# A change to a kernel

A Trainium2 kernel in raw Bass. Each change is traced through the code before it is run; then its result is given, and at the end why.

## The inputs

From the reference program:

~~~python
kernel_name = 'mk_cond_resid_d4_seqx_r4_7bdc89'
~~~

The reference program's inputs, by name, type and shape:

~~~text
x: float32 [128, 64, 1024]
itok_B_8_3872: int32 [128]
itok_B_3_7: int32 [128]
itok_B_4_50: int32 [128]
itok_B_0_31: int32 [128]
L0_cond_log_dt: float32 [64]
L0_cond_C: float32 [64, 64, 2]
L0_cond_log_A_real: float32 [64, 64]
L0_cond_A_imag: float32 [64, 64]
L0_cond_D: float32 [64]
L1_cond_A: float32 [8, 1024, 16]
L1_cond_B: float32 [8, 16, 1024]
L2_cond_A: float32 [64, 1024, 16]
L2_cond_B: float32 [64, 16, 1024]
L3_cond_weights: float32 [32, 64, 64]
L3_cond_biases: float32 [32, 1, 64]
~~~

## The kernel

This version passes the check below. Parts that the changes do not touch are left out, as marked.

~~~python
from contextlib import ExitStack
import concourse.bass as bass
from concourse import mybir
F32 = mybir.dt.float32
F16 = mybir.dt.float16
I32 = mybir.dt.int32
U8 = mybir.dt.uint8
ALU = mybir.AluOpType
ACT = mybir.ActivationFunctionType
P = 128
B = 128
H = 64
L = 1024
J = L // P
N = 64
R = 16
N1, N2, NS = 8, 64, 32
Q = B // 2
G = 1 + N2 * R // P
TC = 32
KPAD = L + P
HALF, QUARTER = L // 2, L // 4
TW, DW = L - QUARTER, QUARTER + P
CH = H // 2
A_SCALE = 64.0
GROW = N1 * R * N2
U = 4
# ... lines 28 to 36 left out
def storage(nc, ctx):
    m = Storage()
    def sb(name, shape, dt):
        return ctx.enter_context(nc.sbuf_tensor(name, shape, dt))
    m.k_rows = nc.dram_tensor("k_rows", (H, 2, KPAD), F16).ap()
    m.d_rows = nc.dram_tensor("d_rows", (H, 2, L), F16).ap()
    m.x1_rows = nc.dram_tensor("x1_rows", (B, H, L), F32).ap()
    m.a_rows = nc.dram_tensor("a_rows", (2 * (N1 + N2) * R, L), F16).ap()
    m.g_rows = nc.dram_tensor("g_rows", (GROW + R, R), F32).ap()
    m.xt = sb("xt", [P, U, L], F32)
    m.toep = sb("toep", [P, U, 2, TW], F16)
    m.diff = sb("diff", [P, U, 2, 2, DW], F16)
    m.common = sb("common", [P, QUARTER], F32)
    m.xS = sb("xS", [P, 2, 2, P], F32)
    m.xSh = sb("xSh", [P, 2, 2, P], F16)
    m.xSl = sb("xSl", [P, 2, 2, P], F16)
    m.xTh = sb("xTh", [P, 2, J, P], F16)
    m.xTl = sb("xTl", [P, 2, J, P], F16)
    m.bt = sb("bt", [P, N1 + N2, 2, J, R], F16)
    m.iwh = sb("iwh", [P, Q, P], F16)
    m.iwl = sb("iwl", [P, Q, P], F16)
    m.g_pairs = sb("g_pairs", [64, Q, 2, R], F32)
    m.own = sb("own", [P, 2, H], F32)
    m.own_g = sb("own_g", [64, 2, R], F32)
    m.mask = sb("mask", [P, L], U8)
    m.ident = sb("ident", [P, P], F32)
    m.eye2 = sb("eye2", [P, H], F32)
    m.x1h = sb("x1h", [P, U, L], F16)
    m.x1l = sb("x1l", [P, U, L], F16)
    m.bsel = sb("bsel", [P, 2, 4, 2, J, R], F16)
    m.asel = sb("asel", [P, U, L], F16)
    m.outt = sb("outt", [P, 2, L], F32)
    m.ids = sb("ids", [P, 4, B], I32)
    m.sel_ids = sb("sel_ids", [1, Q, 2, 2], I32)
# ... lines 71 to 87 stand in the diff
    m.khl = sb("khl", [P, 2, CH * TC], F16)
    m.ps = ctx.enter_context(nc.psum_tensor("ps", [P, 8, 512], F32))
    def sem(name):
        return ctx.enter_context(nc.semaphore(name))
    m.x_loaded = [sem(f"x_loaded{u}") for u in range(XU)]
    m.toep_loaded = [sem(f"toep_loaded{u}") for u in range(U)]
    m.k_rest_stored = sem("k_rest_stored")
# ... lines 95 to 99 left out
    m.turned = m.ps[:, 0:2, :].rearrange("p s (j n) -> p (s j) n", n=P)
# ... lines 101 to 107 left out
def natural_b(m):
    return m.bsel[:].rearrange("p a b c d e -> p (a b c d e)").bitcast(F32)
def transposed_a(m):
    return m.asel[:, 0:2, :], m.asel[:, 2:4, :].rearrange("p s (j n) -> p s j n", j=J)
def by_adapter(turned):
    return turned.rearrange("p j (a r) -> p a j r", r=R)
def group_rows(m):
    return m.a_rows.rearrange("(s n) t -> n s t", s=2)
def load_toeplitz(m, sp, h, u):
    row = h * (2 * KPAD)
    sp.dma_start(m.toep[:, u, :, :], bass.AP(m.k_rows.tensor, row + QUARTER, [[1, P], [KPAD, 2], [1, TW]])).then_inc(m.toep_loaded[u], 16)
    sp.dma_start(m.diff[:, u, :, :, :],
                 bass.AP(m.d_rows.tensor, h * (2 * L), [[1, P], [HALF, 4], [1, DW]])).then_inc(m.toep_loaded[u], 16)
def turn_x(nc, m, u):
    for j in range(J):
        last = nc.tensor.transpose(m.turned[:, j, :], x_slot(m, u)[:, j * P:(j + 1) * P], m.ident[:])
# ... lines 124 to 127 left out
def low_x(nc, m, dve, h, u):
    V = nc.vector
    dve.wait_ge(m.xTh_ready, h + 1)
    V.tensor_tensor(m.xTl[:, u % 2, :, :], m.turned, m.xTh[:, u % 2, :, :], ALU.subtract).then_inc(m.xTl_ready, 1)
    both, high = m.xS[:, u % 2, :, :], m.xSh[:, u % 2, :, :]
    dve.wait_ge(m.second_copied, h + 1)
    V.tensor_tensor(both, m.turned[:, 0:2, :], both, ALU.add).then_inc(m.xS_step, 1)
    dve.wait_ge(m.xS_step, 2 * h + 1)
    V.tensor_copy(high, both).then_inc(m.xS_step, 1)
    dve.wait_ge(m.xS_step, 2 * h + 2)
    V.tensor_tensor(m.xSl[:, u % 2, :, :], both, high, ALU.subtract).then_inc(m.xS_ready, 1)
def load_x1(m, sp, p, u):
    sp.dma_start(m.xt[:, u, :], m.x1_rows.rearrange("b c t -> (b c) t")[bass.ds(p * P, P), :]).then_inc(m.x1_loaded[u], 16)
def setup_stage(nc, m, x, lens, id1, id2, id3, log_dt, C, log_A_real, A_imag, D, A1, B1, bias):
    ps, ident = m.ps, m.ident
    V, S, PE = nc.vector, nc.scalar, nc.tensor
    with ExitStack() as ctx:
        def sb(name, shape, dt):
            return ctx.enter_context(nc.sbuf_tensor(name, shape, dt))
        def sem(name):
            return ctx.enter_context(nc.semaphore(name))
# ... lines 149 to 182 left out
        at, a1c = transposed_a(m)
# ... lines 184 to 216 left out
        with nc.Block() as block:
            @block.sync
            def _(sp):
# ... lines 220 to 229 left out
                for n, v in enumerate((lens, id1, id2, id3)):
                    sp.dma_start(m.ids[:, n, :], v.rearrange("(o b) -> o b", o=1).broadcast_to([P, B])).then_inc(ids_loaded, 16)
# ... lines 232 to 236 left out
                sp.dma_start(m.g_rows[GROW:GROW + R, :], ident[0:R, 0:R]).then_inc(m.g_stored, 16)
# ... lines 238 to 254 left out
            def _(gp):
# ... lines 256 to 267 left out
                for dst, s in ((decay_v, 0), (decay_u, 1)):
                    gp.tensor_tensor(over_h(dst), par[:, 0, :].unsqueeze(2).broadcast_to([P, H, TC]),
                                     step[:, s, :].unsqueeze(1).broadcast_to([P, H, TC]), ALU.mult).then_inc(products, 1)
# ... lines 271 to 274 left out
            def _(act):
# ... lines 276 to 279 left out
                S.activation(m.bt[:, 0:N1, 0, :, :], by_adapter(blocks(2)), ACT.Copy).then_inc(b_high, 1)
                act.wait_ge(a_turned, 1)
                S.activation(at[:, 0, :].rearrange("p (t k) -> p t k", k=J),
                             blocks(4).rearrange("p k t -> p t k"), ACT.Copy, scale=A_SCALE).then_inc(a_high, 1)
# ... lines 284 to 301 left out
                S.activation(a1c[:, 0, :, :], blocks(2), ACT.Copy, scale=A_SCALE).then_inc(a1_high, 1)
            @block.tensor
            def _(pe):
# ... lines 305 to 341 left out
            def _(dve):
# ... lines 343 to 385 left out
                V.tensor_tensor(t(9), t(6), t(8), ALU.subtract).then_inc(angle_ready, 1)
# ... lines 387 to 416 left out
                dve.sem_inc(packed_ready, 1)
                dve.wait_ge(packed_turned, 1)
                V.tensor_copy(par[:], ps[:, 7, 0:4 * H].rearrange("p (n h) -> p n h", n=4)).then_inc(par_ready, 1)
# ... lines 420 to 425 left out
                V.scalar_tensor_tensor(turns_u, cos_u, MAGIC, turns_u, ALU.subtract, ALU.subtract).then_inc(turns_u_ready, 1)
# ... lines 427 to 437 left out
                for half in range(2):
                    hs = slice(half * H // 2, (half + 1) * H // 2)
                    cut = slice(half * H // 2 * TC, (half + 1) * H // 2 * TC)
# ... lines 441 to 454 left out
                    dve.sem_inc(uv_ready, 1)
                def complete_k(q):
# ... lines 457 to 459 left out
                    V.tensor_tensor(k0, k0, k0add[rows, :], ALU.add).then_inc(k_ready, 1)
                def k_low(q):
                    rows = slice(64 * q, 64 * q + 64)
                    dve.wait_ge(k_high, q + 1)
                    V.tensor_tensor(khl[rows, 1, :], k_out[rows, :], khl[rows, 0, :], ALU.subtract).then_inc(khl_ready, 1)
                complete_k(0)
                dve.wait_ge(b_high, 1)
                V.tensor_tensor(m.bt[:, 0:N1, 1, :, :], by_adapter(blocks(2)), m.bt[:, 0:N1, 0, :, :], ALU.subtract).then_inc(b_low, 1)
# ... lines 468 to 471 left out
                V.scalar_tensor_tensor(at[:, 1, :].rearrange("p (t k) -> p t k", k=J), turned, A_SCALE,
                                       at[:, 0, :].rearrange("p (t k) -> p t k", k=J), ALU.mult, ALU.subtract).then_inc(a_low, 1)
# ... lines 474 to 477 left out
                V.scalar_tensor_tensor(a1c[:, 1, :, :], blocks(2), A_SCALE, a1c[:, 0, :, :], ALU.mult, ALU.subtract).then_inc(a1_low, 1)
                dve.wait_ge(ids_loaded, 80)
                step_of(V.tensor_copy(idf[:], m.ids[:]))
# ... lines 481 to 488 left out
                link(V.tensor_copy(m.bias_t[:], ps[:, 4, 0:Q]))
                dve.wait_ge(a1_low, 1)
                dve.wait_ge(b_low, 1)
def channel_stage(nc, m, x, W, A2, B2):
    ps, ident = m.ps, m.ident
    V, S, PE, GP = nc.vector, nc.scalar, nc.tensor, nc.gpsimd
    TURNS = H // XU
    GROUPED = (G - 1) // 2
    PAIR_TURNS = Q // U
    with ExitStack() as ctx:
        def sem(name):
            return ctx.enter_context(nc.semaphore(name))
        tmp = ctx.enter_context(nc.sbuf_tensor("tmp", [P, 2, Q], F32))
        cols = ctx.enter_context(nc.sbuf_tensor("row_cols", [P, 10], F32))
        row_step, rows_ready = sem("row_step"), sem("rows_ready")
        x1_stored = [sem(f"x1_stored{u}") for u in range(XU)]
        low_done = sem("low_done")
        conv_done = sem("conv_done")
# ... lines 507 to 517 stand in the diff
        w_low = sem("w_low")
        g_kept = sem("g_kept")
        b_loaded, a_loaded, a_ordered = sem("b_loaded"), sem("a_loaded"), sem("a_ordered")
        b_turned, a_turned = sem("b_turned"), sem("a_turned")
        b_high, b_low, a_high, a_low = sem("b_high"), sem("b_low"), sem("a_high"), sem("a_low")
        g_done = sem("g_done")
        g_out_ready = sem("g_out_ready")
        nat_b = natural_b(m)
        nat_a = m.outt[:, 0, :]
        by_k = m.outt[:, 1, :]
        at, a1c = transposed_a(m)
        g_out = m.g_out[:]
        conv_low = ps[:, 4, :]
        def conv_high(h2):
            return ps[:, 5 + h2, :]
        conv_common = ps[:, 7, 0:QUARTER]
        group_turned = ps[:, 2:4, :].rearrange("p s (j n) -> p (s j) n", n=P)
        group_g = ps[:, 2, 0:P]
        def turns(eng, body):
            body(0, first=True)
            with eng.Fori(1, GROUPED) as i:
                body(i, group=True, next_group=True)
            body(GROUPED, group=True)
            with eng.Fori(GROUPED + 1, TURNS - 1) as i:
                body(i)
            body(TURNS - 1, last=True)
        with nc.Block() as block:
            @block.sync
            def _(sp):
                def load_x(h, u):
                    sp.dma_start(x_slot(m, u), x[:, bass.ds(h, 1), :].rearrange("b o t -> b (o t)")).then_inc(m.x_loaded[u], 16)
                def body(i, first=False, last=False, group=False, next_group=False):
                    if first:
                        for h in range(3, XU - 1):
                            load_x(h, h)
                    for u in range(XU):
                        h = i * XU + u
                        if not (last and u > U):
                            if not (first and u == 0):
                                sp.wait_ge(conv_done, h)
                            load_toeplitz(m, sp, h + 3, (u + 3) % U)
                        if first and u == 0:
                            load_group(1)
                        if group and u % U == 2:
                            g = 2 * i - 1 + u // U
                            if next_group or u < U:
                                sp.wait_ge(b_turned, g)
                                sp.wait_ge(a_ordered, g)
                                load_group(g + 1)
                        if not (last and u):
                            v = (u + XU - 1) % XU
                            if not (first and u == 0):
                                sp.wait_ge(x1_stored[v], 16 * (i + (1 if u else 0)))
                            load_x(h + XU - 1, v)
                        if first and u == U - 1:
                            sp.wait_ge(m.k_rest_stored, 64)
                        if group and u % U == U - 1:
                            g = 2 * i - 1 + u // U
                            sp.wait_ge(g_out_ready, g + 1)
                            rows = m.g_rows[0:GROW, :].rearrange("(n a) r -> n a r", n=P)
                            sp.dma_start(rows[:, bass.ds((g - 1) * 8, 8), :], g_out.rearrange("p (a r) -> p a r", r=R)).then_inc(m.g_stored, 16)
                            sp.dma_start(group_rows(m)[bass.ds(g * P, P), :, :], at).then_inc(m.a_stored, 16)
                def load_group(g):
                    sp.dma_start(nat_b, B2.rearrange("a r t -> (a r) t")[bass.ds((g - 1) * P, P), :]).then_inc(b_loaded, 16)
                    sp.dma_start(nat_a.rearrange("p (a n) -> p a n", a=8),
                                 A2.rearrange("a (p k) r -> p a (k r)", k=J)[:, bass.ds((g - 1) * 8, 8), :]).then_inc(a_loaded, 16)
                turns(sp, body)
                sp.wait_ge(m.a_stored, 16 * G)
                for u in range(XU):
                    sp.wait_ge(x1_stored[u], 16 * (TURNS + (1 if u == XU - 1 else 0)))
                for p in range(3):
                    load_x1(m, sp, p, p)
# ... lines 590 to 649 stand in the diff
                    act.wait_ge(low_ready, h + 1)
                    act.wait_ge(x1_ready, h + 1)
                    act.dma_start(m.x1_rows[:, bass.ds(h, 1), :].rearrange("b o t -> b (o t)"), x_slot(m, u)).then_inc(x1_stored[u], 16)
                def body(i, first=False, last=False, group=False, next_group=False):
                    for u in range(XU):
                        h = i * XU + u
                        g = 2 * i - 1 + u // U
                        if not (first and u == 0):
                            act.wait_ge(m.xT_done, h + 1)
                            if not (first and u < 2):
                                act.wait_ge(conv_done, h - 1)
                            high_x(nc, m, u)
                        if not (first and u < 2):
                            store_x1(h - 2, (u - 2) % XU)
                        if group and u % U == 0:
                            act.wait_ge(a_loaded, 16 * g)
                            S.activation(by_k.rearrange("p (k a r) -> p k a r", k=J, a=8),
                                         nat_a.rearrange("p (a k r) -> p k a r", a=8, k=J), ACT.Copy).then_inc(a_ordered, 1)
                        if group and u % U == 1:
                            act.wait_ge(b_turned, g)
                            S.activation(m.bt[:, bass.ds(g * 8, 8), 0, :, :], by_adapter(group_turned), ACT.Copy).then_inc(b_high, 1)
                        if group and u % U == 2:
                            act.wait_ge(a_turned, g)
                            act.wait_ge(m.a_stored, 16 * g)
                            S.activation(at[:, 0, :].rearrange("p (t k) -> p t k", k=J),
                                         group_turned.rearrange("p k t -> p t k"), ACT.Copy, scale=A_SCALE).then_inc(a_high, 1)
                        if group and u % U == 3:
                            act.wait_ge(g_done, g)
                            act.wait_ge(m.g_stored, 16 * g)
                            S.activation(g_out, group_g, ACT.Copy, scale=1 / A_SCALE).then_inc(g_out_ready, 1)
                act.sem_inc(g_out_ready, 1)
                turns(act, body)
                store_x1(H - 2, XU - 2)
                for half, ready in enumerate((low_ready, x1_ready)):
                    act.wait_ge(ready, H)
                    cut = slice(half * HALF, (half + 1) * HALF)
                    act.dma_start(m.x1_rows[:, H - 1, cut], x_slot(m, XU - 1)[:, cut]).then_inc(x1_stored[XU - 1], 16)
            @block.vector
            def _(dve):
                def selection_rows():
# ... lines 690 to 733 left out
                    dve.sem_inc(rows_ready, 1)
                def body(i, first=False, last=False, group=False, next_group=False):
                    for u in range(XU):
                        h = i * XU + u
                        g = 2 * i - 1 + u // U
                        xt = x_slot(m, u)
                        if not (last and u == XU - 1):
                            low_x(nc, m, dve, h + 1, u + 1)
                        dve.wait_ge(low_done, h + 1)
                        dve.sem_inc(held, 1)
                        V.copy_predicated(xt[:, 0:HALF], m.mask[:, 0:HALF], conv_low[:, ::-1]).then_inc(low_ready, 1)
                        dve.wait_ge(conv_done, h + 1)
                        V.tensor_copy(m.common[:], conv_common).then_inc(common_added, 1)
                        dve.wait_ge(common_added, 2 * h + 1)
                        high = conv_high(u % 2)
                        V.tensor_tensor(high.rearrange("p (q n) -> p q n", q=2), high.rearrange("p (q n) -> p q n", q=2),
                                        m.common[:].unsqueeze(1).broadcast_to([P, 2, QUARTER]), ALU.add).then_inc(common_added, 1)
                        dve.wait_ge(common_added, 2 * h + 2)
                        dve.sem_inc(held, 1)
                        V.copy_predicated(xt[:, HALF:L], m.mask[:, HALF:L], high[:, ::-1]).then_inc(x1_ready, 1)
                        if group and u % U == 0:
                            dve.wait_ge(b_high, g)
                            cut = bass.ds(g * 8, 8)
                            V.tensor_tensor(m.bt[:, cut, 1, :, :], by_adapter(group_turned), m.bt[:, cut, 0, :, :], ALU.subtract).then_inc(b_low, 1)
                        if group and u % U == 1:
                            dve.wait_ge(a_high, g)
                            V.scalar_tensor_tensor(at[:, 1, :].rearrange("p (t k) -> p t k", k=J), group_turned.rearrange("p k t -> p t k"), A_SCALE,
                                                   at[:, 0, :].rearrange("p (t k) -> p t k", k=J), ALU.mult, ALU.subtract).then_inc(a_low, 1)
# ... lines 762 to 764 left out
            def _(pe):
# ... lines 766 to 770 left out
                def convolve(i, u, early):
# ... lines 772 to 790 left out
                    high = conv_high(u % 2)
# ... lines 792 to 811 left out
                def turn_a(g):
                    pe.wait_ge(a_ordered, g)
                    pe.wait_ge(b_low, g)
                    for k in range(J):
                        last = PE.transpose(group_turned[:, k, :], by_k[:, k * P:(k + 1) * P], ident[:])
                    last.then_inc(a_turned, 1)
                def join(g):
                    pe.wait_ge(a_low, g)
                    for j in range(J):
                        for k, (a, b) in enumerate(((0, 0), (0, 1), (1, 0))):
                            last = PE.matmul(group_g, a1c[:, a, j, :], m.bt[:, bass.ds(g * 8, 8), b, j, :],
                                             start=(j == 0 and k == 0), stop=(j == J - 1 and k == 2))
                    last.then_inc(g_done, 1)
                def body(i, first=False, last=False, group=False, next_group=False):
                    for u in range(XU):
                        if not (last and u == XU - 1):
                            turn(i, u + 1)
                        convolve(i, u, first and u < 2)
                        if group and u % U < 3:
                            (turn_b, turn_a, join)[u % U](2 * i - 1 + u // U)
                turns(pe, body)
def pair_stage(nc, m, out):
    ps, ident = m.ps, m.ident
    V, S, PE, GP = nc.vector, nc.scalar, nc.tensor, nc.gpsimd
    TURNS = Q // U
    with ExitStack() as ctx:
        def sem(name):
            return ctx.enter_context(nc.semaphore(name))
# ... lines 840 to 846 stand in the diff
        turned_done, z_done, qt_done, mq_done, o_done = (sem(n) for n in ("turned_done", "z_done", "qt_done", "mq_done", "o_done"))
        x1Th_ready, x1Tl_ready = sem("x1Th_ready"), sem("x1Tl_ready")
        x1h_ready, x1l_ready = sem("x1h_ready"), sem("x1l_ready")
        zh_ready, zl_ready, qt_ready, qh_ready, ql_ready = (sem(n) for n in ("zh_ready", "zl_ready", "qt_ready", "qh_ready", "ql_ready"))
# ... lines 851 to 857 stand in the diff
            body(0, True, False)
            with eng.Fori(1, TURNS - 1) as i:
                body(i, False, False)
            body(TURNS - 1, False, True)
        with nc.Block() as block:
            @block.sync
            def _(sp):
                def store(p, u):
                    sp.wait_ge(out_ready, p + 1)
                    sp.dma_start(out_dst[bass.ds(p * P, P), :], m.outt[:, u % 2, :]).then_inc(out_stored[u % 2], 16)
                def body(i, first, last):
                    for u in range(U):
                        p = i * U + u
                        if not (last and u):
                            if not (first and u == 0):
                                sp.wait_ge(x1l_ready, p)
                            load_x1(m, sp, p + 3, (u + 3) % U)
                        if not (first and u < 2):
                            store(p - 2, u)
                turns(sp, body)
                store(Q - 2, 0)
                store(Q - 1, 1)
                for u in range(2):
# ... lines 881 to 911 stand in the diff
                    act.wait_ge(turned_done, p + 1)
                    if u >= 2:
                        act.wait_ge(z_done, p - 1)
                    S.activation(m.xTh[:, u % 2, :, :], psT, ACT.Copy).then_inc(x1Th_ready, 1)
                def high(p, u, count):
                    act.wait_ge(m.x1_loaded[u % U], count)
                    S.activation(m.x1h[:, u % U, :], m.xt[:, u % U, :], ACT.Copy).then_inc(x1h_ready, 1)
                def body(i, first, last):
                    for u in range(U):
                        p = i * U + u
                        if not (first and u < 2):
                            act.wait_ge(o_done, p - 1)
                            if not (first and u < 4):
                                act.wait_ge(out_stored[u % 2], 16 * (2 * i + u // 2 - 1))
                            S.activation(m.outt[:, u % 2, :], ps[:, 2 + 2 * (u % 2):4 + 2 * (u % 2), :].rearrange("p s n -> p (s n)"),
                                         ACT.Identity, bias=m.bias_t[:, bass.ds(p - 2, 1)]).then_inc(out_ready, 1)
                        if not (first and u == 0):
                            high_q(p - 1, u - 1)
                        if not (last and u == 3):
                            high_turned(p + 1, (u + 1 if first else 2 + (u + 1) % 2))
                            high(p + 1, u + 1, 16 * (i + 1 + (u + 1) // U))
                def high_q(p, u):
                    act.wait_ge(mq_done, p + 1)
                    S.activation(m.qh[:, u % 2, :], psM, ACT.Copy).then_inc(qh_ready, 1)
                high_turned(0, 0)
                high(0, 0, 16)
                turns(act, body)
                high_q(Q - 1, 1)
                for u in range(2):
                    act.wait_ge(o_done, Q - 1 + u)
                    act.wait_ge(out_stored[u], 16 * (Q // 2 - 1))
                    S.activation(m.outt[:, u, :], ps[:, 2 + 2 * u:4 + 2 * u, :].rearrange("p s n -> p (s n)"),
                                 ACT.Identity, bias=m.bias_t[:, Q - 2 + u:Q - 1 + u]).then_inc(out_ready, 1)
            @block.vector
            def _(dve):
# ... lines 947 to 976 stand in the diff
                            V.tensor_copy(m.qt[rows, part], psQ[rows, part]).then_inc(qt_ready, 1)
# ... lines 978 to 988 stand in the diff
            def _(pe):
                def turn(p, u, count):
                    pe.wait_ge(m.x1_loaded[u % U], count)
                    for j in range(J):
                        last = PE.transpose(psT[:, j, :], m.xt[:, u % U, j * P:(j + 1) * P], ident[:])
                    last.then_inc(turned_done, 1)
                def mix(p, u, bank, early):
# ... lines 996 to 999 left out
                    o = ps[:, 2 + 2 * (u % 2) + bank, :]
                    cut = slice(bank * 512, bank * 512 + 512)
                    for k, (w, xp) in enumerate(((m.iwh, m.x1h), (m.iwh, m.x1l), (m.iwl, m.x1h))):
                        PE.matmul(o, w[:, bass.ds(p, 1), :].rearrange("p o d -> p (o d)"), xp[:, u, cut], start=(k == 0), stop=False)
                def turn_q(p, u):
                    pe.wait_ge(qt_ready, 2 * p + 2)
                    pe.wait_ge(m_selected, 2 * p + 2)
                    PE.matmul(psM, m.mp[:, u % 2, :, :].rearrange("p c n -> p (c n)"), m.qt[:], start=True, stop=True).then_inc(mq_done, 1)
                def add_adapters(p, u, count):
                    pe.wait_ge(ql_ready, p + 1)
                    pe.wait_ge(a_gathered[u], count)
                    for bank in range(2):
# ... lines 1012 to 1018 stand in the diff
                        p = i * U + u
                        has_prev = not (first and u == 0)
                        pu = (u - 1) % U
                        pe.wait_ge(x1Tl_ready, p + 1)
                        if not (last and u == 3):
                            turn(p + 1, u + 1, 16 * (i + 1 + (u + 1) // U))
                        if has_prev:
                            turn_q(p - 1, pu)
                        pe.wait_ge(b_selected, 4 * p + 4)
                        for j in range(J):
                            for k, (xT, b) in enumerate(((m.xTh, 0), (m.xTh, 1), (m.xTl, 0))):
                                done = PE.matmul(psZ, xT[:, u % 2, j, :], m.bsel[:, u % 2, :, b, j, :],
                                                 start=(j == 0 and k == 0), stop=(j == J - 1 and k == 2))
                        done.then_inc(z_done, 1)
                        if has_prev:
                            mix(p - 1, pu, 0, first and u < 3)
                            mix(p - 1, pu, 1, False)
                        pe.wait_ge(zl_ready, p + 1)
                        if has_prev:
                            pe.wait_ge(ql_ready, p)
                        for k, (z, w) in enumerate(((m.zh, m.iwh), (m.zh, m.iwl), (m.zl, m.iwh))):
                            done = PE.matmul(psQ, z[:], w[:, bass.ds(p, 1), :].rearrange("p o d -> p (o d)"), start=(k == 0), stop=(k == 2))
                        done.then_inc(qt_done, 1)
                        if has_prev:
                            add_adapters(p - 1, pu, 16 * (i + 1) if u else 16 * i)
                turn(0, 0, 16)
                turns(pe, body)
                turn_q(Q - 1, 3)
# ... lines 1047 to 1072 left out
~~~

## The check

Each version is built for the chip and then run in the instruction-level simulator with its race detector on. The run must end, and the outputs must be finite and agree with the reference within bounds. A version can fail by a data race, a semaphore race, a deadlock, NaN or inf, wrong values, a read of memory that it has not written, or a refusal by the build. The simulator fills memory that was never written with NaN and refuses most reads of bytes that still belong to an earlier tile.

## Change 1, to the kernel above

~~~diff
--- before.py
+++ after.py
@@ -71,17 +71,16 @@
     m.idx_a = sb("idx_a", [P, Q], I32)
     m.idx_g = sb("idx_g", [P, Q], I32)
     m.idx_w = sb("idx_w", [P, Q], I32)
-    m.idx_now = sb("idx_now", [P, U, 2], I32)
     m.bias_t = sb("bias_t", [P, Q], F32)
-    m.zh = sb("zh", [P, 64], F16)
-    m.zl = sb("zl", [P, 64], F16)
-    m.qt = sb("qt", [64, P], F32)
-    m.mp = sb("mp", [64, 2, 2, 64], F32)
+    m.zh = sb("zh", [P, P], F16)
+    m.zl = sb("zl", [P, P], F16)
+    m.qt = sb("qt", [P, P], F32)
+    m.mp = sb("mp", [P, 2, 2, 64], F32)
     m.qh = sb("qh", [P, 2, P], F16)
-    m.ql = sb("ql", [64, 2, P], F16)
-    m.wnow = sb("wnow", [P, U, H], F32)
-    m.wboth = sb("wboth", [P, 2, P], F32)
-    m.gnow = sb("gnow", [64, U, R], F32)
+    m.ql = sb("ql", [P, 2, P], F16)
+    m.wnow = sb("wnow", [P, 2 * U, H], F32)
+    m.wboth = sb("wboth", [P, U, P], F32)
+    m.gnow = sb("gnow", [64, 2 * U, R], F32)
     m.idf = sb("idf", [P, 4, B], F32)
     m.g_out = sb("g_out", [P, P], F32)
     m.colf = sb("colf", [P, 4], F32)
@@ -507,11 +506,10 @@
         common_added = sem("common_added")
         low_ready = sem("low_ready")
         x1_ready = sem("x1_ready")
-        idx_copied = sem("idx_copied")
         held = sem("held")
         held_gather = sem("held_gather")
-        w_gathered = [sem(f"w_gathered{u}") for u in range(U)]
-        g_gathered = [sem(f"g_gathered{u}") for u in range(U)]
+        w_gathered = [sem(f"w_gathered{u}") for u in range(2 * U)]
+        g_gathered = [sem(f"g_gathered{u}") for u in range(2 * U)]
         w_both = sem("w_both")
         w_plus = sem("w_plus")
         w_high = sem("w_high")
@@ -590,60 +588,55 @@
             @block.gpsimd
             def _(gp):
                 w_src = W.rearrange("s c d -> (s c) d")
-                def gather_w(q, v):
-                    GP.tensor_copy(m.idx_now[:, v, 0:1], m.idx_w[:, bass.ds(q, 1)]).then_inc(idx_copied, 1)
-                    gp.wait_ge(idx_copied, q + 1)
+                def gather_w(q):
+                    v = q % (2 * U)
                     gp.sem_inc(held_gather, 1)
                     gp.indirect_dma_start(m.wnow[:, v, :], None, w_src,
-                                          bass.IndirectOffsetOnAxis(ap=m.idx_now[:, v, 0:1], axis=0)).then_inc(w_gathered[v], 16)
-                def keep_w(i, first=False, last=False):
-                    for u in range(U):
-                        q = i * U + u
-                        if not (last and u):
-                            if not (first and u == 0):
-                                gp.wait_ge(w_both, q)
-                            gather_w(q + 3, (u + 3) % U)
-                        gp.wait_ge(w_gathered[u], 16 * (i + 1))
-                        GP.tensor_tensor(m.wnow[:, u, :], m.wnow[:, u, :], m.eye2[:], ALU.add).then_inc(w_plus, 1)
-                        gp.wait_ge(w_plus, q + 1)
-                        both = m.wboth[:, u % 2, :]
-                        GP.tensor_tensor(both.rearrange("p (b d) -> p b d", b=2), m.wnow[:, u:u + 1, :].broadcast_to([P, 2, H]),
-                                         m.own[:], ALU.mult).then_inc(w_both, 1)
-                        gp.wait_ge(w_both, q + 1)
-                        high = m.iwh[:, bass.ds(q, 1), :].rearrange("p o d -> p (o d)")
-                        GP.tensor_copy(high, both).then_inc(w_high, 1)
-                        gp.wait_ge(w_high, q + 1)
-                        GP.tensor_tensor(m.iwl[:, bass.ds(q, 1), :].rearrange("p o d -> p (o d)"), both, high,
-                                         ALU.subtract).then_inc(w_low, 1)
-                def gather_g(q, v):
-                    GP.tensor_copy(m.idx_now[:, v, 1:2], m.idx_g[:, bass.ds(q, 1)]).then_inc(idx_copied, 1)
-                    gp.wait_ge(idx_copied, Q + q + 1)
+                                          bass.IndirectOffsetOnAxis(ap=m.idx_w[:, q:q + 1], axis=0)).then_inc(w_gathered[v], 16)
+                def keep_w(k):
+                    slots = slice(U * (k % 2), U * (k % 2) + U)
+                    pairs = slice(U * k, U * k + U)
+                    for v in range(U * (k % 2), U * (k % 2) + U):
+                        gp.wait_ge(w_gathered[v], 16 * (k // 2 + 1))
+                    GP.tensor_tensor(m.wnow[:, slots, :], m.wnow[:, slots, :],
+                                     m.eye2[:].unsqueeze(1).broadcast_to([P, U, H]), ALU.add).then_inc(w_plus, 1)
+                    gp.wait_ge(w_plus, k + 1)
+                    if k:
+                        gp.wait_ge(w_low, k)
+                    GP.tensor_tensor(m.wboth[:].rearrange("p q (b d) -> p q b d", b=2),
+                                     m.wnow[:, slots, :].unsqueeze(2).broadcast_to([P, U, 2, H]),
+                                     m.own[:].unsqueeze(1).broadcast_to([P, U, 2, H]), ALU.mult).then_inc(w_both, 1)
+                    gp.wait_ge(w_both, k + 1)
+                    GP.tensor_copy(m.iwh[:, pairs, :], m.wboth[:]).then_inc(w_high, 1)
+                    gp.wait_ge(w_high, k + 1)
+                    GP.tensor_tensor(m.iwl[:, pairs, :], m.wboth[:], m.iwh[:, pairs, :], ALU.subtract).then_inc(w_low, 1)
+                def gather_g(q):
+                    v = q % (2 * U)
                     gp.sem_inc(held_gather, 1)
                     gp.indirect_dma_start(m.gnow[:, v, :], None, m.g_rows,
-                                          bass.IndirectOffsetOnAxis(ap=m.idx_now[0:64, v, 1:2], axis=0)).then_inc(g_gathered[v], 16)
-                def keep_g(i, first=False, last=False):
-                    for u in range(U):
-                        q = i * U + u
-                        if not (last and u):
-                            if not (first and u == 0):
-                                gp.wait_ge(g_kept, q)
-                            gather_g(q + 3, (u + 3) % U)
-                        gp.wait_ge(g_gathered[u], 16 * (i + 1))
-                        GP.tensor_tensor(m.g_pairs[:, bass.ds(q, 1), :, :].rearrange("p o b r -> p (o b) r"),
-                                         m.gnow[:, u:u + 1, :].broadcast_to([64, 2, R]), m.own_g[:], ALU.mult).then_inc(g_kept, 1)
-                def all_pairs(gather, keep):
-                    for q in range(3):
-                        gather(q, q)
-                    keep(0, first=True)
-                    with gp.Fori(1, PAIR_TURNS - 1) as i:
-                        keep(i)
-                    keep(PAIR_TURNS - 1, last=True)
+                                          bass.IndirectOffsetOnAxis(ap=m.idx_g[0:64, q:q + 1], axis=0)).then_inc(g_gathered[v], 16)
+                def keep_g(k):
+                    slots = slice(U * (k % 2), U * (k % 2) + U)
+                    for v in range(U * (k % 2), U * (k % 2) + U):
+                        gp.wait_ge(g_gathered[v], 16 * (k // 2 + 1))
+                    GP.tensor_tensor(m.g_pairs[:, U * k:U * k + U, :, :], m.gnow[:, slots, :].unsqueeze(2).broadcast_to([64, U, 2, R]),
+                                     m.own_g[:].unsqueeze(1).broadcast_to([64, U, 2, R]), ALU.mult).then_inc(g_kept, 1)
+                def all_pairs(gather, keep, read):
+                    for q in range(U):
+                        gather(q)
+                    for k in range(PAIR_TURNS):
+                        if k < PAIR_TURNS - 1:
+                            if k:
+                                gp.wait_ge(read, k)
+                            for q in range(U * (k + 1), U * (k + 2)):
+                                gather(q)
+                        keep(k)
                 gp.wait_ge(rows_ready, 1)
-                all_pairs(gather_w, keep_w)
+                all_pairs(gather_w, keep_w, w_both)
                 gp.wait_ge(m.g_stored, 16 * G)
-                all_pairs(gather_g, keep_g)
-                gp.wait_ge(w_low, Q)
-                gp.wait_ge(g_kept, Q)
+                all_pairs(gather_g, keep_g, g_kept)
+                gp.wait_ge(w_low, PAIR_TURNS)
+                gp.wait_ge(g_kept, PAIR_TURNS)
             @block.scalar
             def _(act):
                 def store_x1(h, u):
@@ -840,7 +833,6 @@
         a_gathered = [sem(f"a_gathered{u}") for u in range(U)]
         out_stored = [sem(f"out_stored{u}") for u in range(2)]
         cleared = sem("cleared")
-        a_idx = sem("a_idx")
         held_gather = sem("held_gather")
         b_selected = sem("b_selected")
         m_selected = sem("m_selected")
@@ -851,7 +843,7 @@
         out_ready = sem("out_ready")
         psT = ps[:, 0:2, :].rearrange("p s (j n) -> p (s j) n", n=P)
         psZ = ps[:, 6, 0:64]
-        psQ = ps[0:64, 7, 0:P]
+        psQ = ps[:, 7, 0:P]
         psM = ps[:, 7, P:2 * P]
         out_dst = out.rearrange("b c t -> (b c) t")
         def turns(eng, body):
@@ -881,31 +873,51 @@
                     sp.wait_ge(out_stored[u], 16 * (Q // 2))
             @block.gpsimd
             def _(gp):
+                def load_ids(p):
+                    _, ids = nc.values_load_multi_w_load_instructions(
+                        m.sel_ids[:].rearrange("o q b l -> o (q b l)")[:, 4 * p:4 * p + 4 * U],
+                        engines=(mybir.EngineType.Pool,), min_val=0, max_val=N2 - 1,
+                        skip_runtime_bounds_check_because="an adapter's number is below the count of its table's adapters")
+                    return ids
+                def select(ids, u):
+                    for n in range(4):
+                        table = m.bt[:, N1:, :, :, :] if n % 2 else m.bt[:, 0:N2, :, :, :]
+                        GP.tensor_copy(m.bsel[:, u % 2, n, :, :, :].rearrange("p s j r -> p (s j r)"),
+                                       table[:, bass.ds(ids[n], 1), :, :, :].rearrange("p o s j r -> p (o s j r)")).then_inc(b_selected, 1)
+                def gather_a(p):
+                    gp.sem_inc(held_gather, 1)
+                    gp.indirect_dma_start(m.asel[:, p % U, :], None, m.a_rows,
+                                          bass.IndirectOffsetOnAxis(ap=m.idx_a[:, p:p + 1], axis=0)).then_inc(a_gathered[p % U], 16)
                 GP.memset(m.qt[:], 0.0).then_inc(cleared, 1)
                 GP.memset(m.mp[:], 0.0).then_inc(cleared, 1)
-                gp.wait_ge(cleared, 2)
+                GP.memset(m.zh[:], 0.0).then_inc(cleared, 1)
+                GP.memset(m.zl[:], 0.0).then_inc(cleared, 1)
+                gp.wait_ge(cleared, 4)
                 for slot in range(2):
                     for copy in range(2):
                         for b in range(2):
                             GP.tensor_copy(m.mp[32 * b:32 * b + 32, slot, copy, 32 * b:32 * b + R],
                                            ident[32 * b:32 * b + 32, 32 * b:32 * b + R]).then_inc(cleared, 1)
-                gp.wait_ge(cleared, 10)
-                def body(i, first, last):
-                    for u in range(U):
-                        p = i * U + u
-                        if not first:
-                            gp.wait_ge(o_done, p - U + 1)
-                        GP.tensor_copy(m.idx_now[:, u, 0:1], m.idx_a[:, bass.ds(p, 1)]).then_inc(a_idx, 1)
-                        gp.wait_ge(a_idx, p + 1)
-                        gp.sem_inc(held_gather, 1)
-                        gp.indirect_dma_start(m.asel[:, u, :], None, m.a_rows,
-                                              bass.IndirectOffsetOnAxis(ap=m.idx_now[:, u, 0:1], axis=0)).then_inc(a_gathered[u], 16)
-                        if not (first and u < 2):
-                            gp.wait_ge(mq_done, p - 1)
-                        for copy in range(2):
-                            GP.tensor_copy(m.mp[:, u % 2, copy, :].rearrange("p (b l r) -> p b l r", b=2, l=2)[:, :, 1, :],
-                                           m.g_pairs[:, bass.ds(p, 1), :, :].rearrange("p o b r -> p (o b) r")).then_inc(m_selected, 1)
-                turns(gp, body)
+                gp.wait_ge(cleared, 12)
+                ids = load_ids(0)
+                select(ids[0:4], 0)
+                for p in range(U):
+                    gather_a(p)
+                for p in range(Q):
+                    if p + 1 < Q:
+                        if (p + 1) % U == 0:
+                            ids = load_ids(p + 1)
+                        if p:
+                            gp.wait_ge(z_done, p)
+                        select(ids[4 * ((p + 1) % U):4 * ((p + 1) % U) + 4], p + 1)
+                    if p >= 2:
+                        gp.wait_ge(mq_done, p - 1)
+                    for copy in range(2):
+                        GP.tensor_copy(m.mp[0:64, p % 2, copy, :].rearrange("p (b l r) -> p b l r", b=2, l=2)[:, :, 1, :],
+                                       m.g_pairs[:, p, :, :]).then_inc(m_selected, 1)
+                    if 1 <= p <= Q - U:
+                        gp.wait_ge(o_done, p)
+                        gather_a(p + U - 1)
             @block.scalar
             def _(act):
                 def high_turned(p, u):
@@ -947,30 +959,15 @@
                 def low_turned(p, u):
                     dve.wait_ge(x1Th_ready, p + 1)
                     V.tensor_tensor(m.xTl[:, u % 2, :, :], psT, m.xTh[:, u % 2, :, :], ALU.subtract).then_inc(x1Tl_ready, 1)
-                def load_ids(p, pairs):
-                    _, ids = nc.values_load_multi_w_load_instructions(
-                        m.sel_ids[:].rearrange("o q b l -> o (q b l)")[:, bass.ds(4 * p, 4 * pairs)],
-                        engines=(mybir.EngineType.DVE,), min_val=0, max_val=N2 - 1,
-                        skip_runtime_bounds_check_because="an adapter's number is below the count of its table's adapters")
-                    return ids
-                def select(ids, u):
-                    for n in range(4):
-                        table = m.bt[:, N1:, :, :, :] if n % 2 else m.bt[:, 0:N2, :, :, :]
-                        V.tensor_copy(m.bsel[:, u % 2, n, :, :, :].rearrange("p s j r -> p (s j r)"),
-                                      table[:, bass.ds(ids[n], 1), :, :, :].rearrange("p o s j r -> p (o s j r)")).then_inc(b_selected, 1)
                 def body(i, first, last):
                     for u in range(U):
                         p = i * U + u
                         dve.wait_ge(z_done, p + 1)
-                        V.tensor_scalar(m.zh[:], psZ, 1 / A_SCALE, None, ALU.mult).then_inc(zh_ready, 1)
+                        V.tensor_scalar(m.zh[:, 0:64], psZ, 1 / A_SCALE, None, ALU.mult).then_inc(zh_ready, 1)
                         dve.wait_ge(zh_ready, p + 1)
-                        V.scalar_tensor_tensor(m.zl[:], psZ, 1 / A_SCALE, m.zh[:], ALU.mult, ALU.subtract).then_inc(zl_ready, 1)
+                        V.scalar_tensor_tensor(m.zl[:, 0:64], psZ, 1 / A_SCALE, m.zh[:, 0:64], ALU.mult, ALU.subtract).then_inc(zl_ready, 1)
                         if not (last and u == 3):
                             low_turned(p + 1, u + 1)
-                        if u == 0:
-                            ids = load_ids(p + 2, 2 if last else U)
-                        if not (last and u >= 2):
-                            select(ids[4 * u:4 * u + 4], u)
                         dve.wait_ge(qt_done, p + 1)
                         for b in range(2):
                             rows, part = slice(32 * b, 32 * b + 32), slice(64 * b, 64 * b + 64)
@@ -978,11 +975,8 @@
                         dve.wait_ge(x1h_ready, p + 1)
                         V.tensor_tensor(m.x1l[:, u, :], m.xt[:, u, :], m.x1h[:, u, :], ALU.subtract).then_inc(x1l_ready, 1)
                         dve.wait_ge(qh_ready, p + 1)
-                        V.tensor_tensor(m.ql[:, u % 2, :], psM[0:64, :], m.qh[0:64, u % 2, :], ALU.subtract).then_inc(ql_ready, 1)
-                dve.wait_ge(cleared, 10)
-                ids = load_ids(0, 2)
-                for p in range(2):
-                    select(ids[4 * p:4 * p + 4], p)
+                        V.tensor_tensor(m.ql[:, u % 2, :], psM, m.qh[:, u % 2, :], ALU.subtract).then_inc(ql_ready, 1)
+                dve.wait_ge(cleared, 12)
                 low_turned(0, 0)
                 turns(dve, body)
             @block.tensor
@@ -1012,7 +1006,7 @@
                         o = ps[:, 2 + 2 * (u % 2) + bank, :]
                         cut = slice(bank * 512, bank * 512 + 512)
                         PE.matmul(o, m.qh[:, u % 2, :], m.asel[:, u, cut], start=False, stop=False)
-                        last = PE.matmul(o, m.ql[:, u % 2, :], m.asel[0:64, u, cut], start=False, stop=True)
+                        last = PE.matmul(o, m.ql[:, u % 2, :], m.asel[:, u, cut], start=False, stop=True)
                     last.then_inc(o_done, 1)
                 def body(i, first, last):
                     for u in range(U):
~~~

### Trace

1. Hunks in order.
   - Storage: `idx_now` goes. `zh`, `zl` grow to 128 columns, `qt`, `mp`, `ql` to 128 partitions, `wnow` and `gnow` to 8 slots, `wboth` to 4.
   - Channel semaphores: `idx_copied` goes, and `w_gathered` and `g_gathered` become 8 each.
   - Channel gpsimd: the W and g gathers are unrolled with static columns of `idx_w` and `idx_g`, and the keeps take four pairs at once.
   - Pair semaphores: `a_idx` goes. `psQ` covers all partitions of bank 7.
   - Pair gpsimd: it takes over `load_ids` and `select`, clears `zh` and `zl`, and gathers `asel` from `idx_a`.
   - Pair vector: selection leaves, `zh[:, 0:64]` is written, `ql` covers 128 rows.
   - Pair tensor: the `ql` matmul contracts over 128 rows.

2. Space. Per partition: `zh` and `zl` +128 B each, `wnow` +1024, `wboth` +1024, `gnow` +256, `idx_now` −32, so +2528 B. The partition growth of `qt`, `mp` and `ql` costs nothing per partition. The setup temporaries are left out, so no total can be formed. The channel stage's net seven added semaphores are few against the 256 on the core, of which some are reserved.

3. W gathers, `U = 4`, `PAIR_TURNS = 16`. Pairs 0–3 go to slots 0–3 first. At k=0 pairs 4–7 go to slots 4–7 with no wait, and those slots are fresh. `keep_w(0)` waits `w_gathered[0..3] >= 16`. At k=1, `gp.wait_ge(read, k)` is `w_both >= 1`, then pairs 8–11 overwrite slots 0–3. The readers of those slots are the in-place add and the multiply of k=0; the multiply increments `w_both` and came after the wait on `w_plus`. At k=2 `w_both >= 2` frees slots 4–7, and `keep_w(2)` waits 16·(1+1)=32 on slots 0–3. At k=14 pairs 60–63 are gathered into slots 4–7. At k=15 the wait is 16·8=128: slots 4–7 have then had eight gathers. Each slot has its own semaphore, and its next gather is issued after the previous count was waited for. No shared-count race.

4. Can `wboth`, now one buffer for four pairs, be overwritten early? For k>0, `gp.wait_ge(w_low, k)` precedes the multiply. `w_low` k is the subtract that reads `wboth` for k−1, and it followed `w_high`. Both readers are finished. Writes to `iwh[:, pairs, :]` and `iwl` are disjoint for each k. The end waits, `w_low >= 16` and `g_kept >= 16`, equal the new counts.

5. Shapes. `wnow[:, slots, :]` is [128,4,64], and unsqueezed and broadcast it is [128,4,2,64]; `own` becomes the same; the output is `wboth` viewed as [128,4,2,64]. That is three free dimensions, and the kept `V.tensor_tensor(m.bt[:, cut, 1, :, :], by_adapter(group_turned), ...)` has a three-free-dimension operand that cannot be merged in the same instruction. For g: [64,4,2,16] on all three operands. All lie in SBUF, so the ban on GpSimd touching PSUM is not met.

6. Who writes the indices? The copies to `idx_now` came after `gp.wait_ge(rows_ready, 1)` and read `idx_w` and `idx_g`. The gathers now read the same columns after the same wait. `idx_a` is read in the next stage, after the channel block. The lines of `selection_rows` are left out, but these readers stand no earlier than the old ones. g rows still wait `m.g_stored, 16 * G`. For g, k=1 waits `g_kept >= 1` before slots 0–3 are refilled.

7. Clearing in the pair stage. Four memsets, `gp.wait_ge(cleared, 4)`, then 2·2·2=8 copies make 12. Both `gp` and `dve` wait for 12. `V.tensor_scalar(m.zh[:, 0:64], ...)` follows `dve.wait_ge(cleared, 12)`. PE reads all of `zh` and `zl` after `zl_ready`, which the vector engine gives after that wait, so columns 64–127 are zero and ordered. `qt` rows 64–127 are zero from the memset, and PE reads them after `qt_ready`. `mp` rows 64–127 are zero, ordered by `m_selected`.

8. Values. `psQ` rows 64–127 become products of zero weights, hence zero; `qt` copies only rows 0–63. `psM` contracts 64 extra rows of zero times zero. `ql` now has rows 64–127, multiplied by `asel` rows 64–127. `psM` has its two copies in rows 0–63 and 64–127, and `group_rows` holds both halves of A. The added term is low q times low A, a small term of the exact product. Nothing drifts from the reference.

9. Bank 7: `psQ` and `psM` now share all four quadrants. The Trainium skill, on PSUM, says that a `first_mm` matmul clears the bits of the bank in the quadrants written, and that two engines there at once collide. Does Q(p) meet a reader of `psM`? PE waits `ql_ready >= p` before Q(p). `ql` of p−1 is the last reader of that `psM`, and it waited `qh_ready`. Does `turn_q(p)` meet a reader of `psQ`? It waits `qt_ready >= 2p+2`, both copies. `psM` is a single start/stop matmul and the Q group of three is not interleaved with it, so cleared bits break no open sum. Closed.

10. Selection on gpsimd. Before the loop, pair 0 fills slot 0, giving `b_selected` 4. At p=0 pair 1 fills slot 1 without a wait: fresh, count 8. At p=1 `z_done >= 1` precedes pair 2 into slot 0, whose reader was Z(0). At p=30 `z_done >= 30` says Z(29) is done, and slot 31%2=1 was read by Z(29). At p=62 pair 63 makes 256. PE waits `4 * p + 4`, 256 for p=63. Ids reload at p+1=4, 8, …, 60; the last slice is 240..256 of 256 elements. Pair 61 takes `ids[4:8]`, as it should. In PE's Z the slot is `u % 2`, the parity of p.

11. `mp` and `asel`. `mp[..., p % 2]` waits `mq_done >= p-1`, thus `turn_q(p-2)` finished. `m_selected` reaches 2p+2. `gather_a(p + U - 1)` after `o_done >= p`: p=1 refills slot 0 once `add_adapters(0)` is done; p=60 gathers pair 63. Pair 4 is the second in slot 0, count 32. PE at p=5 waits 16·(1+1)=32. At u=0 with i=2 it asks 32 for slot 3, pair 7, which is the second gather. Agreement.

12. Is there a cycle? At p gpsimd waits `z_done` p, `mq_done` p−1 and `o_done` p. `o_done` p comes from `add_adapters(p-1)` in PE's body p, after `turn_q(p-1)` (needs `m_selected` 2p, given at gpsimd trip p−1), Z(p) (needs `b_selected` 4p+4, given at p−1), and `zl_ready`, `ql_ready` from the vector engine. ACT's `high_q(p-1)` follows `o_done >= p-1`. None needs a later gpsimd trip. Waiting for `mq_done` p−1 asks `turn_q(p-2)`, earlier in PE.

13. Did removing the selects from the vector engine drop an order? `zl(p)` before Z(p+1) is kept by `pe.wait_ge(zl_ready, p + 1)`. `xTl` is rewritten after `z_done >= p+1`. `ql` slots are guarded through `qh_ready`, since ACT waited `o_done`. None used `b_selected`.

14. Are the new Pool register loads a fault? Sixteen ids are live at a time, as in the old vector loop; but they are loaded 16 times in unrolled code. How the builder recycles registers is not shown, and the Trainium skill does not say. This remains an open risk of a refusal, not a finding. `bsel` and `asel` alias stage-two buffers, but SP waited `m.a_stored` 16·G, and the selection starts after the channel block.

15. No fault was reached. The riskiest new access is the write of `bsel` by gpsimd against PE's read, closed by `gp.wait_ge(z_done, p)` and `pe.wait_ge(b_selected, 4 * p + 4)`. Next comes the widened `psQ`, closed by the `ql_ready` wait. The remaining risk is the build: registers and the untotalled setup space. The forecast is a pass.

Verdict before the run: it passes the check (chance of passing: 80 in 100).

### Result

The version passed the check. It also gave the right result on a Trainium2 chip.

## Why change 1 passed

A near version failed with a data race:

~~~text
RaceCondition: Serialization hazard (Pool instruction with Q7 core 2 reading SBUF partitions 32-47 then Pool instruction with Q7 core 0 reading SBUF partitions 32-47): the earlier instruction completes at semaphore $219 >= 16 and engine Pool has only waited for $219 >= 0 when the current instruction issues; two Q7 cores both reading, or both writing, the same 16 SBUF partitions at the same time can corrupt data and hang the Pool engine (seen on trn2 hardware). Make the Pool engine wait for the earlier instruction's completion before it issues the current one.
Earlier instruction:
[cut]
~~~

From that version to this one:

~~~diff
--- before.py
+++ after.py
@@ -889,8 +889,4 @@
                     gp.indirect_dma_start(m.asel[:, p % U, :], None, m.a_rows,
                                           bass.IndirectOffsetOnAxis(ap=m.idx_a[:, p:p + 1], axis=0)).then_inc(a_gathered[p % U], 16)
-                ids = load_ids(0)
-                select(ids[0:4], 0)
-                for p in range(U):
-                    gather_a(p)
                 GP.memset(m.qt[:], 0.0).then_inc(cleared, 1)
                 GP.memset(m.mp[:], 0.0).then_inc(cleared, 1)
@@ -904,4 +900,8 @@
                                            ident[32 * b:32 * b + 32, 32 * b:32 * b + R]).then_inc(cleared, 1)
                 gp.wait_ge(cleared, 12)
+                ids = load_ids(0)
+                select(ids[0:4], 0)
+                for p in range(U):
+                    gather_a(p)
                 for p in range(Q):
                     if p + 1 < Q:
~~~

The risk is in the four copies with b=1, which read `ident[32 * b:32 * b + 32, 32 * b:32 * b + R]` from partition 32. Q7 cores are counted from an operand's start partition, so core 0 serves 32–47 there. In a Pool instruction starting at partition 0, core 2 serves those partitions.

The near version issued `select(ids[0:4], 0)` and the four `gather_a(p)` first, with no Pool wait on the gathers' completion; `cleared` counts only the memsets and copies. Its message names core 2 reading 32–47, then core 0 reading 32–47, with $219 at 16 needed and 0 waited for. The pair is likely a gather, whose index read `m.idx_a[:, p:p + 1]` starts at 0 and whose `a_gathered` rises by 16, and a b=1 copy. The selects bring `b_selected` only to 4, which does not fit 16.

Here the memsets are waited for by `gp.wait_ge(cleared, 4)` and the copies by `gp.wait_ge(cleared, 12)` before any id load, select or gather. Later Pool compute and gather operands in this block start at partition 0, `m.mp[0:64, ...]` included, so the core map no longer shifts. The rule comes from the message.

The trace in hindsight. The steps on slots and counts (3, 4, 10, 11, 12) carry the pass. Step 7 quotes the wait for 4 and counts 2·2·2=8 copies to 12, the very waits that matter, but uses them only for the order of data. No step compares the start partition 32 of the b=1 copies with Pool instructions starting at 0, so the real risk was left unexamined; step 15 names `bsel` instead. Step 14's doubt about Pool registers and step 2's untotalled space are settled: the version built and ran. Step 6 rests on the left-out `selection_rows` lines, and step 8's "low A" on left-out lines that fill `idx_a`.

To carry over. When Pool instructions are moved or added, compare the start partitions of earlier and later ones, neighbouring or not, gathers included. Where a start of 32 meets a start of 0 on the same 16 partitions, both reading or both writing, look for what makes the Pool engine wait for the earlier one's completion.
